# A change to a kernel

A Trainium2 kernel in raw Bass. Each change is traced through the code before it is run; then its result is given, and at the end why.

## The inputs

From the reference program:

~~~python
kernel_name = 'mk_xattn_seq_d1_seqx_r8_8bf6b4'
~~~

The reference program's inputs, by name, type and shape:

~~~text
x: float32 [8, 256, 256]
ctx_2048: float32 [8, 1601, 256]
mask_BxS2_bf1: bool [8, 1601]
L0_xattn_Wq: float32 [256, 256]
L0_xattn_Wk: float32 [256, 256]
L0_xattn_Wv: float32 [256, 256]
L0_xattn_Wo: float32 [256, 256]
L0_xattn_ln_gamma: float32 [256]
L0_xattn_ln_beta: float32 [256]
L0_xattn_gate: float32 [1]
~~~

## The kernel

This version passes the check below. Parts that the changes do not touch are left out, as marked.

~~~python
import struct
from contextlib import ExitStack
import numpy as np
import concourse.bass as bass
from concourse import mybir
ALU = mybir.AluOpType
ACT = mybir.ActivationFunctionType
AX = mybir.AxisListType
F32 = mybir.dt.float32
BF16 = mybir.dt.bfloat16
U8 = mybir.dt.uint8
F32R = mybir.dt.float32r
P = 128
B, T, S, D = 8, 256, 1601, 256
HEADS, HD = 16, 16
SCALE = HD ** -0.5
EPS = 1e-5
MASKED = -1e30
TC = T // P
DC = D // P
SC = -(-S // P)
SPAD = SC * P
SLAST = S - (SC - 1) * P
QUAD = 4
QUADS = HEADS // QUAD
STEPS = QUADS * SC
PARTS = 2
NEGS = 2
BLOCK = 32
TILE = P // 2
PAIRS = HEADS // 2
NEG_ROW = 2 * HD
MASK_ROW = NEG_ROW + NEGS
LOW_ROW = MASK_ROW + 1
ALL_ROWS = LOW_ROW + HD
K_ROWS = ((0, 0), (HD, 0), (LOW_ROW, 1))
Q_ROWS = ((0, 0), (HD, 1), (LOW_ROW, 0))
PIECES = 4
S_EVEN = S + S % 2
CUTS = [min(2 * -(-S_EVEN * p // (2 * PIECES)), S) for p in range(PIECES + 1)]
FIND = 512
BIG = S // FIND
TAIL = S - BIG * FIND
TAIL_EVEN = TAIL + TAIL % 2
BIG_FINDS = QUAD * TC * BIG
FINDS = BIG_FINDS + 2
LINKS = 4
PROBS = 4
WHOLE = 3
DMA = 16
AUDIO_DMAS = -(-SC // 4)
KHALF = 2
LEAD = 18
SEARCHES = sorted(
    ((SC * q - LEAD + n * SC // FINDS) % STEPS, q, n, (SC * q - LEAD + n * SC // FINDS < 0) * 1)
    for q in range(QUADS) for n in range(FINDS)
)
SEARCHES.sort(key=lambda f: (f[0], f[3], f[1], f[2]))
LAST_SEARCH = max(s for s, q, n, d in SEARCHES if q == QUADS - 1 and d == 0)
SIDES = {
    1: "XT0 XT1", 3: "O3- QT0", 5: "XT2 XT3", 7: "A0- XT4", 9: "XT5 QP0", 11: "QP1 ", 13: "XT6 K0",
    15: "K1", 17: "O0 K2", 19: "K3", 21: "F0-", 23: "F1-",
    25: "V0 V1", 27: "V2 V3", 29: "O1 V4", 31: "V5 V6", 33: "V7", 35: "V8", 37: "V9",
    39: "K4", 41: "K5", 43: "O2 K6", 45: "K7", 47: "V10", 49: "V11", 51: "V12",
}
def batch_ahead(name):
    if name.endswith("-"):
        return -1
    return 0 if name in ("O0", "O1", "O2", "", "", "") else 1
UNITS = [(step, name.strip("-").rstrip("0123456789"), int(name.strip("-").lstrip("XTKVQPOAFM")), batch_ahead(name))
         for step, names in sorted(SIDES.items()) for name in names.split()]
FIRST_ORDER = "QT0 QP0 QP1 XT0 XT1 XT2 XT3 XT4 XT5 XT6 K0 V0 V1 K1 V2 V3 K2 K3 V4 V5 V6 V7 V8 K4 K5 K6 K7 V9 V10 V11 V12".split()
FIRST_AT = {f"{u[1]}{u[2]}": at for at, u in enumerate(UNITS) if u[3] == 1}
FIRST_UNITS = [FIRST_AT[name] for name in FIRST_ORDER]
PER = {k: sum(u[1] == k for u in UNITS) for k in {u[1] for u in UNITS}}
FIRST_GROUPS = ((0, 4), (4, 8), (8, SC))
SECOND_DMAS = -(-SC // 2)
STATS_FROM = 20
EPS_STEP = STATS_FROM + SC + 1
REFINE_STEP = EPS_STEP + 2
MIXES = {}
for k in range(STEPS):
    straddles = k % 2 == 1 and k % SC == 0
    MIXES.setdefault((k - k % 2 + (4 if straddles else 2)) % STEPS, []).append(k)
MIXED_COPY = {2 * -(-SC * (q + 1) // 2) % STEPS: q for q in range(QUADS)}
FREE_STEP = LAST_SEARCH + 1
LAST_QUAD = SC * (QUADS - 1)
LAST_MIXES = {}
for k in range(STEPS):
    if k < FREE_STEP or k == LAST_QUAD - 1:
        at = k + (2 if k > 0 and k % SC == 0 else 1)
    elif k < LAST_QUAD:
        at = min(k + 2 + (LAST_QUAD - k) % 2, LAST_QUAD)
    else:
        at = min(k + 2 + (k - LAST_QUAD + 1) % 2, STEPS)
    LAST_MIXES.setdefault(at % STEPS, []).append(k)
LAST_MIXED_COPY = {SC * (q + 1) % STEPS: q for q in range(QUADS)}
def mixes(b, k):
    if k == 0:
        return [(b - 1, step) for step in (LAST_MIXES if b == B else MIXES)[k] if 0 <= b - 1 < B]
    return [(b, step) for step in (LAST_MIXES if b == B - 1 else MIXES).get(k, ()) if 0 <= b < B]
def mixed_copy(b, k):
    if k == 0:
        return (b - 1, QUADS - 1) if 0 <= b - 1 < B else None
    q = (LAST_MIXED_COPY if b == B - 1 else MIXED_COPY).get(k)
    return (b, q) if q is not None and 0 <= b < B else None
SCORE_BANKS, FOUND_BANKS, SIDE_BANKS = 2, 3, 2
HALVES = 2 * STEPS
def score_place(b, at):
    if b < B - 1 or at < 2 * FREE_STEP:
        return at % SCORE_BANKS
    return (at - 2 * FREE_STEP) % (SCORE_BANKS + FOUND_BANKS)
def last_score(b, at):
    for back in range(1, HALVES):
        n = at - back
        if score_place(b if n >= 0 else b - 1, n % HALVES) == score_place(b, at):
            return n
    return None
PE_ORDER = "fAfBf"
PAIR_DMAS = (2 + 2 * len(K_ROWS), 2 * len(K_ROWS))
Q_DMAS = 2 * len(Q_ROWS)
def first_slot(at):
    return FIRST_UNITS.index(at) % (SIDE_BANKS + SCORE_BANKS)
def last_first_unit(slot, at=None):
    before = FIRST_UNITS if at is None else FIRST_UNITS[:FIRST_UNITS.index(at)]
    return [first for first in before if first_slot(first) == slot][-1:]
def last_use(entries, at, banks, b):
    for back in range(0, 2):
        for n in range(at - 1 if back == 0 else len(entries) - 1, -1, -1):
            if n % banks == at % banks and 0 <= b - back + entries[n][3] < B:
                return n, -back
    return None
def xattn_kernel(nc, x, ctx, mask, wq, wk, wv, wo, gamma, beta, gate, out):
    with ExitStack() as stack:
        def sb(name, shape, dt=F32):
            return stack.enter_context(nc.sbuf_tensor(name, shape, dt))
        def ps(name, shape, dt=F32):
            return stack.enter_context(nc.psum_tensor(name, shape, dt))
        def sem(name):
            return stack.enter_context(nc.semaphore(name))
        q_scratch = nc.dram_tensor("q_scratch", (PARTS, KHALF, P, T), F32, kind="Internal").ap()
        neg_scratch = nc.dram_tensor("neg_scratch", (QUADS, BLOCK, P), F32, kind="Internal").ap()
        bias_scratch = nc.dram_tensor("bias_scratch", (B, SPAD), F32, kind="Internal").ap()
        scores = ps("scores", [P, SCORE_BANKS, 2 * T])
        found = ps("found", [P, FOUND_BANKS, 512])
        mixed = ps("mixed", [P, 512])
        sides = ps("sides", [P, SIDE_BANKS, 512])
# ... lines 148 to 217 left out
        rstd_ready = sem("rstd_ready")
        normed = sem("normed")
        audio_high = sem("audio_high")
        v_mask = sem("v_mask")
        audio_in = [sem(f"audio_in{g}") for g in range(AUDIO_DMAS)]
        second_in = [sem(f"second_in{g}") for g in range(SECOND_DMAS)]
# ... lines 224 to 243 left out
        def wait(eng, semaphore, value):
            if value <= 0:
                return
            eng.wait_ge(semaphore, value)
        def wait_pair(eng, pair, times):
            eng.wait_ge(pair_in[pair], DMA * PAIR_DMAS[pair % 2] * times)
        def wait_quad(eng, q, times):
            for pair in (2 * q, 2 * q + 1):
                wait_pair(eng, pair, times)
        def exists(b):
            return 0 <= b < B
        def run_batches(eng, body):
            for b in range(-1, B + 1):
                body(b)
        def side_units(b, k):
            return [(u[1], u[2], b + u[3], at) for at, u in enumerate(UNITS)
                    if u[0] == k and b >= 0 and 0 <= b + u[3] < B]
        def first_unit(name):
            kind = name.rstrip("0123456789")
            return kind, int(name[len(kind):]), 0, FIRST_AT[name]
        def second_audio(g):
            if g < PROBS:
                return probs[:, g, DC * D:DC * D + 2 * D].rearrange("p (c d) -> p c d", d=D)
            return (residual, result, attn)[g - PROBS][:, :, :]
        def raw_audio(n, c):
            return second_audio(c // 2)[:, c % 2, :] if n == 1 else audio[:, c, :]
        def audio_loaded(n, c):
            return (second_in[c // 2], DMA) if n == 1 else (audio_in[c // 4], DMA * (n if n > 1 else 1))
        def groups_of(n):
            if n == 0:
                return [(m, lo, hi) for m, (lo, hi) in enumerate(FIRST_GROUPS)]
            return [(len(FIRST_GROUPS) + n - 1, 0, SC)]
        def is_first(n, at):
            return n == 0 and UNITS[at][3] == 1
        def side_bank(at, n):
            if not is_first(n, at):
                return sides[:, at % SIDE_BANKS, :]
            slot = first_slot(at)
            return sides[:, slot, :] if slot < SIDE_BANKS else scores[:, slot - SIDE_BANKS, :]
        def searches(b, k):
            return [(b + d, q, n, at) for at, (s, q, n, d) in enumerate(SEARCHES)
                    if s == k and 0 <= b + d < B]
        def find_of(n):
            if n >= BIG_FINDS:
                return 1 - n % 2, 0, BIG
            par, piece, c, pair = 1 - n % 2, n // 2 % BIG, n // (2 * BIG) % TC, n // (2 * BIG * TC)
            return 2 * pair + par, c, piece
        def row_tiles(b, k):
            found_first = [find_of(n)[0] % 2 for _, _, n, _ in searches(b, k)][:1] or [1]
            return (1 - found_first[0], found_first[0])
        def score_bank(b, at):
            place = score_place(b, at)
            return scores[:, place, :] if place < SCORE_BANKS else found[:, place - SCORE_BANKS, :]
        def parts_of_k(n, half):
            return k_first if n == 0 and half == 1 else k_parts
        def audio_places(index):
            group, i = divmod(index, DC)
            whole = audio_t[:, index % WHOLE, :]
            if index < PER["XT"] - 1:
                return whole, (slice(0, P), i, slice(4 * P * group, 4 * P * (group + 1)))
            return (whole[:, 0:DC * SLAST].rearrange("p (i s) -> p i s", i=DC),
                    (slice(0, P), slice(0, DC), slice(P * (SC - 1), S)))
        def split_audio(engine, index):
            whole, where = audio_places(index)
            engine.tensor_tensor(audio_lo[where], whole, audio_hi[where].bitcast(F32),
                                 ALU.subtract).then_inc(audio_low, 1)
        def project(out, stationary, moving):
            products = [(i, a, b) for i in range(DC) for a, b in ((0, 0), (0, 1), (1, 0))]
            for at, (i, a, b) in enumerate(products):
                mm = nc.tensor.matmul(out, stationary(a, i), moving(b, i),
                                      start=(at == 0), stop=(at == len(products) - 1))
            return mm
        def weight_bank(n):
            return (found[:, 1, :], found[:, 2, :], scores[:, 0, :], found[:, 0, :])[n]
        def normalise(engine, n, c):
            rows = P if c < SC - 1 else SLAST
            engine.tensor_scalar(audio[0:rows, c, :], raw_audio(n, c)[0:rows], mean_var[0:rows, c, 0:1],
                                 rstd[0:rows, c:c + 1],
                                 ALU.subtract, ALU.mult).then_inc(normed, 1)
        block = stack.enter_context(nc.Block())
        def load_audio(sp, b, groups=range(AUDIO_DMAS)):
            wait(sp, full["XT"], PER["XT"] * b)
            for g in groups:
                if g < AUDIO_DMAS - 1:
                    sp.dma_start(audio[:, 4 * g:4 * g + 4, :],
                                 ctx[b, 4 * P * g:4 * P * (g + 1), :].rearrange("(c p) d -> p c d", p=P))\
                      .then_inc(audio_in[g], DMA)
                else:
                    sp.dma_start(audio[0:SLAST, SC - 1, :], ctx[b, (SC - 1) * P:S, :])\
                      .then_inc(audio_in[g], DMA)
        def load_second(sp):
            for g in range(SECOND_DMAS):
                if g < SECOND_DMAS - 1:
                    sp.dma_start(second_audio(g), ctx[1, 2 * P * g:2 * P * (g + 1), :].rearrange("(c p) d -> p c d", p=P))\
                      .then_inc(second_in[g], DMA)
                else:
                    sp.dma_start(second_audio(g)[0:SLAST, 0, :], ctx[1, (SC - 1) * P:S, :]).then_inc(second_in[g], DMA)
        def load_text(sp, b):
            wait(sp, full["QT"], b)
            sp.dma_start(text[:, :, :], x[b].rearrange("(c p) d -> p c d", p=P)).then_inc(text_in, DMA)
        @block.sync
        def _(sp):
            def load_weight(n):
                sp.dma_start(w_in[:, n], (wk, wv, wq, wo)[n].rearrange("(c p) d -> p c d", p=P))\
                  .then_inc(w_loaded[n], DMA)
            sp.dma_start(mask_u8[:, :], mask).then_inc(mask_in, DMA)
            load_audio(sp, 0, [0])
            load_weight(2)
            load_text(sp, 0)
            load_audio(sp, 0, range(1, AUDIO_DMAS))
            for n in (0, 1):
                load_weight(n)
            load_weight(3)
            load_second(sp)
            sp.wait_ge(bias_ready, 1)
            sp.dma_start(bias_scratch, bias).then_inc(bias_stored, DMA)
            def load_q(n):
# ... lines 361 to 367 left out
                if n == 0:
                    sp.wait_ge(pool_ready, 1)
                for par in range(2):
                    for row, part in Q_ROWS:
                        first = TILE * par + row
                        sp.dma_start(q_rows[first:first + HD, n % 2].bitcast(F32),
                                     q_scratch[part].rearrange("h (s j d) t -> j d (h s) t", j=2, d=HD)[par])\
                          .then_inc(q_in, DMA)
            def load_k(n, q):
                wait(sp, k_low, PER["K"] * n + PIECES * (q // 2 + 1))
                wait(sp, scores_full, HALVES * (n - 1) + 2 * SC * (q + 1))
                if n == 0:
                    sp.wait_ge(ones_ready, q + 1)
                for par in range(2):
                    row = TILE * par + MASK_ROW
                    sp.dma_start(k_rows[row:row + 1, 2 * q:2 * q + 2, :].bitcast(F32),
                                 bias_scratch[n:n + 1, :].unsqueeze(1).broadcast_to([1, 2, SPAD]))\
                      .then_inc(pair_in[2 * q], DMA)
                for j in range(QUAD):
                    frm = P // 2 * (q % 2) + HD * j
                    for row, part in K_ROWS:
                        first = TILE * (j % 2) + row
                        sp.dma_start(k_rows[first:first + HD, 2 * q + j // 2, 0:S].bitcast(F32),
                                     parts_of_k(n, q // 2)[frm:frm + HD, part, 0:S].bitcast(F32))\
                          .then_inc(pair_in[2 * q + j // 2], DMA)
            def load_neg(n, q):
                sp.wait_ge(max_turned, QUADS * n + q + 1)
                wait(sp, neg_in[q], 2 * DMA * n)
                sp.dma_start(neg_scratch[q].rearrange("r (i t) -> i r t", i=P // BLOCK), neg_turned[:, :])                  .then_inc(neg_stored[q], DMA)
                sp.wait_ge(neg_stored[q], DMA * (n + 1))
                rows = neg_scratch[q].rearrange("(p a s) t -> a p (s t)", a=2, s=2 * TC)
                for par in range(2):
                    row = TILE * par + NEG_ROW
                    sp.dma_start(q_rows[row:row + NEGS, n % 2, 2 * q:2 * q + 2, :].bitcast(F32)
                                   .rearrange("p h t -> p (h t)"), rows[par, 0:NEGS]).then_inc(neg_in[q], DMA)
            sp.wait_ge(bias_stored, DMA)
            def body(b):
# ... lines 405 to 426 left out
                if b == 0:
                    sp.wait_ge(normed, 2 * SC)
                if exists(b):
                    wait(sp, taken["F"], PER["F"] * b)
# ... lines 431 to 442 left out
        def _(pe):
            pe.wait_ge(ident_ready, 1)
            def transpose_weight(n):
                pe.wait_ge(w_loaded[n], DMA)
                for i in range(DC):
                    for o in range(DC):
                        mm = nc.tensor.transpose(weight_bank(n)[:, D * i + P * o:D * i + P * (o + 1)],
                                                 w_in[:, n, o, P * i:P * (i + 1)], ident[:, :])
                mm.then_inc(full["W"], 1)
            def transpose_mask():
                pe.wait_ge(mask_f_ready, 1)
                for c in range(SC):
                    mm = nc.tensor.transpose(found[:, 0, B * c:B * (c + 1)], mask_f[:, P * c:P * (c + 1)],
                                             ident[0:B, 0:B])
                mm.then_inc(full["MT"], 1)
            def free_first(at):
                _, kind, index, _ = UNITS[at]
                pe.wait_ge(k_low if kind == "K" else taken[kind], index + 1)
            def free_side(b, at):
# ... lines 462 to 467 left out
                if b == 0 and (last is None or last[1] < 0):
                    for first in last_first_unit(at % SIDE_BANKS):
                        free_first(first)
                elif last is not None:
                    _, kind, index, d = UNITS[last[0]]
                    pe.wait_ge(taken[kind], PER[kind] * (b + last[1] + d - (kind == "K")) + index + 1)
            def unit(kind, index, n, at):
# ... lines 475 to 494 left out
                elif kind == "XT":
                    if index < PER["XT"] - 1:
                        group, i = divmod(index, DC)
                        pe.wait_ge(normed, SC * n + 4 * group + 4)
                        for c in range(4):
                            mm = nc.tensor.transpose(side[:, P * c:P * (c + 1)],
                                                     audio[:, 4 * group + c, P * i:P * (i + 1)], ident[:, :])
                    else:
                        pe.wait_ge(normed, SC * (n + 1))
                        for i in range(DC):
                            mm = nc.tensor.transpose(side[:, P * i:P * i + SLAST],
# ... lines 506 to 538 left out
            def score(b, k, half):
# ... lines 540 to 546 left out
                if b == 0 and at < SCORE_BANKS:
                    for first in last_first_unit(SIDE_BANKS + at):
                        free_first(first)
                if c == 0 and half == 0:
                    pe.wait_ge(neg_in[q], 2 * DMA * (b + 1))
                first = TILE * row_tiles(b, k)[half]
                for j in range(2):
                    mm = nc.tensor.matmul(score_bank(b, at)[:, T * j:T * (j + 1)],
                                          k_rows[first:first + ALL_ROWS, 2 * q + j, P * c:P * (c + 1)],
                                          q_rows[first:first + ALL_ROWS, b % 2, 2 * q + j, :],
                                          start=True, stop=True)
                mm.then_inc(scores_full, 1)
            def find(b, body_b, q, n, at):
# ... lines 560 to 571 left out
                j, c, piece = find_of(n)
                first = TILE * (j % 2)
                rows = slice(first, first + ALL_ROWS)
                bank = found[:, at % FOUND_BANKS, :]
                if piece < BIG:
                    pair = 2 * q + j // 2
# ... lines 578 to 585 left out
                                              start=True, stop=True)
                mm.then_inc(found_full, 1)
            def mix(b, k):
                q, c = divmod(k, SC)
                pe.wait_ge(probs_ready, HALVES * b + 2 * k + 2)
                if c == 0:
                    wait(pe, mixed_taken, QUADS * b + q)
                if q == 0:
                    pe.wait_ge(taken["V"], SC * b + c + 1)
                if q == 0 and c == 0:
                    pe.wait_ge(v_mask, b + 1)
                tiles = row_tiles(b, k)
                for j in range(QUAD):
                    at = 2 * tiles.index(j % 2) + j // 2
                    mm = nc.tensor.matmul(mixed[32 * j:32 * j + HD + 1, 0:T], v_rows[:, b % 2, c, QUAD * q + j, :],
                                          probs[:, k % PROBS, T * at:T * (at + 1)],
                                          start=(c == 0), stop=(c == SC - 1))
                mm.then_inc(mixed_done, 1)
            def body(b):
                for k in range(STEPS):
                    finds = iter(searches(b, k))
                    for what in PE_ORDER + "f" * FINDS:
                        if what in "AB" and exists(b):
                            score(b, k, "AB".index(what))
                        if what == "f":
                            search = next(finds, None)
                            if search is not None:
                                batch, q, n, at = search
                                find(batch, b, q, n, at)
                    for of, step in mixes(b, k):
                        mix(of, step)
                    for kind, index, n, at in side_units(b, k):
                        free_side(b, at)
                        unit(kind, index, n, at)
            def setup():
                transpose_mask()
                transpose_weight(2)
                for name in FIRST_ORDER:
                    if name == "XT2":
                        transpose_weight(0)
                        transpose_weight(1)
                    if name == "V4":
                        pe.wait_ge(taken["MT"], 1)
                        transpose_weight(3)
                    kind, index, n, at = first_unit(name)
                    free_side(-1, at)
                    unit(kind, index, n, at)
                pe.wait_ge(dve_ready, 1)
            setup()
            run_batches(pe, body)
        @block.scalar
        def _(act):
            act.dma_start(gamma_c[:, :], gamma.rearrange("(c p) -> p c", p=P),
                          allow_slow_non_contiguous=True).then_inc(consts_in, DMA)
            act.dma_start(beta_c[:, :], beta.rearrange("(c p) -> p c", p=P),
                          allow_slow_non_contiguous=True).then_inc(consts_in, DMA)
            act.dma_start(gate_c[:, :], gate.partition_broadcast(P)).then_inc(consts_in, DMA)
            act.wait_ge(mask_in, DMA)
            act.wait_ge(mask_pad, 1)
            nc.scalar.activation(mask_f[:, 0:S], mask_u8[:, :], ACT.Copy).then_inc(mask_f_ready, 1)
            act.wait_ge(mask_f_ready, 1)
            nc.scalar.activation(bias, mask_f[:, :], ACT.Copy, bias=MASKED, scale=-MASKED)\
                .then_inc(bias_ready, 1)
            act.wait_ge(consts_in, 3 * DMA)
            nc.scalar.activation(tanh_gate[:, :], gate_c[:, :], ACT.Tanh).then_inc(gate_ready, 1)
            def take_weight(n, count):
                act.wait_ge(full["W"], count)
                to = w_hi[:, n] if n < 2 else w_t[:, n - 2]
                nc.scalar.activation(to.rearrange("p i o -> p (i o)"), weight_bank(n), ACT.Copy)\
                    .then_inc(taken["W"], 1)
            def take_mask():
                act.wait_ge(full["MT"], 1)
                nc.scalar.activation(mask_t[:, :, :].rearrange("p c b -> p (c b)"), found[:, 0, 0:SC * B],
                                     ACT.Copy).then_inc(taken["MT"], 1)
            def take(kind, index, n, at):
                side = side_bank(at, n)
                if kind == "XT":
                    act.wait_ge(full["XT"], PER["XT"] * n + index + 1)
                    wait(act, audio_low, PER["XT"] * n + max(index + 1 - WHOLE, 0))
                    last_unit = index == PER["XT"] - 1
                    if not last_unit:
                        group, i = divmod(index, DC)
                        spans = [(i, 4 * P * group, 4 * P, 0)]
                    else:
                        spans = [(i, P * (SC - 1), SLAST, P * i) for i in range(DC)]
                    for i, to, width, frm in spans:
                        whole = audio_t[:, index % WHOLE, SLAST * i * last_unit:SLAST * i * last_unit + width]
                        for tile in (whole, audio_hi[:, i, to:to + width])[:2 if n == 0 else 1]:
                            last = nc.scalar.activation(tile, side[:, frm:frm + width], ACT.Identity,
                                                        bias=beta_c[:, i:i + 1], scale=gamma_c[:, i:i + 1])
                    last.then_inc(taken["XT"], 1)
                elif kind == "QT":
                    act.wait_ge(full["QT"], n + 1)
                    nc.scalar.activation(text_t[:, :, :].rearrange("p i t -> p (i t)"), side[:, 0:DC * T],
                                         ACT.Copy).then_inc(taken["QT"], 1)
                elif kind == "QP":
                    act.wait_ge(full["QP"], PER["QP"] * n + index + 1)
                    wait(act, q_stored, DMA * n)
                    nc.scalar.activation(q_parts[:, 0, T * index:T * (index + 1)], side[:, 0:T], ACT.Copy, scale=SCALE)\
                        .then_inc(q_high, 1)
                elif kind == "K":
                    half, piece = divmod(index, PIECES)
                    act.wait_ge(full["K"], PER["K"] * n + index + 1)
                    lo, hi = CUTS[piece], CUTS[piece + 1]
                    if n == 0:
                        if index == PIECES:
                            act.wait_ge(bias_stored, DMA)
                        nc.scalar.activation(parts_of_k(n, half)[:, 0, lo:hi], side[:, 0:hi - lo], ACT.Copy)\
                            .then_inc(k_high, 1)
                    else:
                        act.wait_ge(k_low, PER["K"] * n + index - 1)
                        nc.scalar.activation(k_whole[:, piece % 2, 0:hi - lo], side[:, 0:hi - lo], ACT.Copy)\
                            .then_inc(taken["K"], 1)
                elif kind == "V":
                    act.wait_ge(full["V"], PER["V"] * n + index + 1)
                    if index == 0 and n == 0:
                        act.wait_ge(taken["MT"], 1)
                    if index == 0 and n == 1:
                        for q in (2, 3):
                            wait_quad(act, q, 1)
                    if index == 0:
                        wait(act, mixed_done, STEPS * (n - 1))
                    rows = P if index < SC - 1 else SLAST
                    nc.scalar.activation(v_rows[0:rows, n % 2, index, :, 0:HD],
                                         side[0:rows, 0:D].rearrange("p (h d) -> p h d", d=HD),
                                         ACT.Copy, scale=mask_t[0:rows, index, n:n + 1]).then_inc(taken["V"], 1)
                elif kind == "A":
                    act.wait_ge(full["A"], n + 1)
                    nc.scalar.activation(attn_t[:, :, :].rearrange("p m t -> p (m t)"), side[:, :], ACT.Copy)\
                        .then_inc(taken["A"], 1)
            def body(b):
                for k in range(STEPS):
                    if b == 0 and k == 0:
                        act.wait_ge(normed, SC + 2 * PROBS)
                    if exists(b):
                        wait(act, mixed_done, STEPS * b + k - PROBS + 1)
                        for half in range(2):
                            at = 2 * k + half
                            act.wait_ge(scores_full, HALVES * b + at + 1)
                            nc.scalar.activation(probs[:, k % PROBS, 2 * T * half:2 * T * (half + 1)],
                                                 score_bank(b, at), ACT.Exp)\
                                .then_inc(probs_ready, 1)
                    for unit in side_units(b, k):
                        take(*unit)
            def setup():
                take_mask()
                take_weight(2, 1)
                act.wait_ge(dve_ready, 1)
                for name in FIRST_ORDER:
                    if name == "XT2":
                        take_weight(0, 2)
                        take_weight(1, 3)
                    if name == "V4":
                        take_weight(3, 4)
                    take(*first_unit(name))
            setup()
            run_batches(act, body)
        @block.vector
        def _(dve):
            nc.vector.memset(mask_f[:, S:SPAD], 0.0).then_inc(mask_pad, 1)
            nc.vector.memset(audio_hi[:, :, S:S_EVEN].bitcast(F32), 0.0).then_inc(even_pad, 1)
            nc.vector.memset(audio_lo[:, :, S:S_EVEN].bitcast(F32), 0.0).then_inc(even_pad, 1)
            nc.vector.memset(mean_var[:, :, :], 1.0)
            nc.vector.memset(minus_half[:, :], -0.5)
            nc.vector.memset(neg_parts[:, :].bitcast(F32), 0.0)
            for buf in range(2):
                nc.vector.memset(v_rows[64:P, buf, SC - 1], 0.0)
            nc.vector.memset(mixed[:, :], 0.0).then_inc(dve_ready, 1)
            dve.wait_ge(dve_ready, 1)
            dve.wait_ge(ident_ready, 1)
            def search(b, q, n, at):
                quad = QUADS * b + q
                j, c, piece = find_of(n)
                dve.wait_ge(found_full, FINDS * quad + n + 1)
                bank = found[:, at % FOUND_BANKS, :]
                if piece < BIG:
                    row = TC * (2 * (j % 2) + j // 2) + c
                    last = nc.vector.tensor_reduce(piece_max[:, q % 2, row, piece:piece + 1], bank[:, 0:FIND],
                                                   AX.X, ALU.max)
                else:
                    first = 2 * TC * (j % 2)
                    last = nc.vector.tensor_reduce(
                        piece_max[:, q % 2, first:first + 2 * TC, piece],
                        bank[:, 0:2 * TC * TAIL_EVEN].rearrange("p (i s) -> p i s", s=TAIL_EVEN)[:, :, 0:TAIL],
                        AX.X, ALU.max)
                last.then_inc(found_taken, 1)
            def split_max(b, q, link):
                quad = QUADS * b + q
                if link == 0:
                    dve.wait_ge(found_taken, FINDS * (quad + 1))
                    nc.vector.tensor_reduce(neg_max[:, :], piece_max[:, q % 2], AX.X, ALU.max, negate=True)\
                        .then_inc(max_chain, 1)
                    return
                dve.wait_ge(max_chain, (LINKS - 1) * quad + link)
# ... lines 780 to 789 left out
            def chained(nb, nq):
                return nb == B - 1 or nb == 0 and nq == 0
            def split_weights():
                for n in range(2):
                    dve.wait_ge(taken["W"], n + 2)
                    nc.vector.tensor_tensor(w_lo[:, n].rearrange("p i o -> p (i o)"), weight_bank(n),
                                            w_hi[:, n].rearrange("p i o -> p (i o)").bitcast(F32),
                                            ALU.subtract).then_inc(w_low, 1)
            def take(kind, index, n, at):
                side = side_bank(at, n)
                if kind == "K" and n == 0:
                    dve.wait_ge(k_high, index + 1)
                    half, piece = divmod(index, PIECES)
                    lo, hi = CUTS[piece], CUTS[piece + 1]
                    parts = parts_of_k(n, half)
                    nc.vector.tensor_tensor(parts[:, 1, lo:hi], side[:, 0:hi - lo],
                                            parts[:, 0, lo:hi].bitcast(F32), ALU.subtract)\
                        .then_inc(k_low, 1)
                elif kind == "QP":
                    dve.wait_ge(q_high, PER["QP"] * n + index + 1)
                    part = slice(T * index, T * (index + 1))
                    nc.vector.scalar_tensor_tensor(q_parts[:, 1, part], side[:, 0:T], SCALE, q_parts[:, 0, part].bitcast(F32),
                                                   ALU.mult, ALU.subtract).then_inc(taken["QP"], 1)
                elif kind == "O":
                    quad = QUADS * n + index
                    if quad == 0:
                        dve.wait_ge(normed, 2 * SC)
                    dve.wait_ge(full["O"], quad + 1)
                    sums = side[:, 0:TC * P].rearrange("p (c j e) -> p c j e", c=TC, j=QUAD)
                    nc.vector.reciprocal(inv_sum[:, :, :], sums[:, :, :, HD]).then_inc(inverted, 1)
                    dve.wait_ge(inverted, quad + 1)
                    width = QUAD * HD
                    nc.vector.tensor_tensor(
                        attn[:, :, width * index:width * (index + 1)].rearrange("p c (j d) -> p c j d", j=QUAD),
                        sums[:, :, :, 0:HD],
                        inv_sum[:, :, :].unsqueeze(3).broadcast_to([P, TC, QUAD, HD]),
                        ALU.mult).then_inc(taken["O"], 1)
                elif kind == "XT" and n == 0:
                    dve.wait_ge(taken["XT"], index + 1)
                    split_audio(nc.vector, index)
                elif kind == "F":
                    dve.wait_ge(full["F"], PER["F"] * n + index + 1)
                    dve.wait_ge(residual_in, DMA * (n + 1))
                    if n == 0:
                        dve.wait_ge(gate_ready, 1)
                    wait(dve, stored, DMA * n)
                    nc.vector.scalar_tensor_tensor(
                        result[:, index, :], side[:, 0:D], tanh_gate[:, 0:1], residual[:, index, :], ALU.mult, ALU.add)\
                        .then_inc(taken["F"], 1)
            def statistics(n, c):
                if c % 4 == 0 or n == 1:
                    dve.wait_ge(*audio_loaded(n, c))
                rows = P if c < SC - 1 else SLAST
                nc.vector.bn_stats(bn[0:rows, c, :], raw_audio(n, c)[0:rows]).then_inc(stats, 1)
            def aggregate(n, c):
                rows = P if c < SC - 1 else SLAST
                dve.wait_ge(stats, SC * n + c + 1)
                nc.vector.bn_aggr(mean_var[0:rows, c, :], bn[0:rows, c, :]).then_inc(moments, 1)
            def add_eps(group, lo, hi, done):
                dve.wait_ge(moments, done)
                nc.vector.tensor_scalar(var_eps[:, lo:hi], mean_var[:, lo:hi, 1], EPS, None, ALU.add)\
                    .then_inc(eps_added, 1)
            def refine(link, group, lo, hi):
                y, t = rstd0[:, lo:hi], [newton[:, i, lo:hi] for i in range(2)]
                if link == 0:
                    dve.wait_ge(powered, group + 1)
                    nc.vector.tensor_tensor(t[0], y, y, ALU.mult).then_inc(newton_chain, 1)
                    return
                dve.wait_ge(newton_chain, 2 * group + link)
                if link == 1:
                    nc.vector.scalar_tensor_tensor(t[1], var_eps[:, lo:hi], -0.5, t[0], ALU.mult, ALU.mult)\
                        .then_inc(newton_chain, 1)
                else:
                    nc.vector.scalar_tensor_tensor(rstd[:, lo:hi], t[1], 1.5, y, ALU.add, ALU.mult)\
                        .then_inc(rstd_ready, 1)
            def gather(n, lo, hi):
                for c in range(lo, hi):
                    statistics(n, c)
                    if c > lo:
                        aggregate(n, c - 1)
                aggregate(n, hi - 1)
            def centre(group, lo, hi):
                for link in range(3):
                    refine(link, group, lo, hi)
                dve.wait_ge(rstd_ready, group + 1)
                for c in range(lo, hi):
                    normalise(nc.vector, 0, c)
            def normalisation(n, k):
                if not exists(n) or n == 1:
                    return []
                pieces = []
                if k == STATS_FROM:
                    wait(dve, normed, SC * n)
                if STATS_FROM <= k < STATS_FROM + SC:
                    pieces.append(lambda: statistics(n, k - STATS_FROM))
                if STATS_FROM < k <= STATS_FROM + SC:
                    pieces.append(lambda: aggregate(n, k - STATS_FROM - 1))
                if k == EPS_STEP:
                    pieces.append(lambda: add_eps(*groups_of(n)[0], SC * (n + 1)))
                if k == REFINE_STEP:
                    pieces += [lambda i=i: refine(i, *groups_of(n)[0]) for i in range(2)]
                if k == REFINE_STEP + 1:
                    pieces.append(lambda: refine(2, *groups_of(n)[0]))
                return pieces
            def setup():
                first, second, third = groups_of(0)
                gather(0, *first[1:])
                add_eps(*first, first[2])
                centre(*first)
                gather(0, *second[1:])
                add_eps(*second, second[2])
                take(*first_unit("QP0"))
                gather(0, *third[1:])
                add_eps(*third, third[2])
                take(*first_unit("QP1"))
                centre(*second)
                centre(*third)
                take(*first_unit("XT0"))
                take(*first_unit("XT1"))
                split_weights()
                take(*first_unit("XT2"))
                take(*first_unit("XT3"))
                take(*first_unit("K0"))
                for name in ("XT4", "XT5", "XT6", "K1", "K2", "K3"):
                    take(*first_unit(name))
                dve.wait_ge(normed, SC)
                gather(1, 0, SC)
                add_eps(*groups_of(1)[0], 2 * SC)
                for name in ("K4", "K5", "K6", "K7"):
                    take(*first_unit(name))
                for link in range(3):
                    refine(link, *groups_of(1)[0])
            setup()
            def body(b):
                for k in range(STEPS):
                    pieces = normalisation(b + 2, k)
                    for nb, nq, n, at in searches(b, k):
                        search(nb, nq, n, at)
                        if n == FINDS - 1:
                            split_max(nb, nq, 0)
                            if chained(nb, nq):
                                for link in range(1, LINKS):
                                    split_max(nb, nq, link)
                        elif n < LINKS - 1 and QUADS * nb + nq > 0:
                            of, quad = nb - (nq == 0), (nq - 1) % QUADS
                            if not chained(of, quad):
                                split_max(of, quad, n + 1)
                        if pieces:
                            pieces.pop(0)()
                    for unit in side_units(b, k):
                        take(*unit)
                    if mixed_copy(b, k):
                        of, q = mixed_copy(b, k)
                        quad = QUADS * of + q
                        dve.wait_ge(mixed_done, STEPS * of + SC * (q + 1))
                        wait(dve, full["O"], quad)
                        nc.vector.tensor_copy(mixed_sb[:, :], mixed[:, 0:T]).then_inc(mixed_taken, 1)
                    for piece in pieces:
                        piece()
            run_batches(dve, body)
        @block.gpsimd
        def _(pool):
            nc.gpsimd.memset(ident[:, :], 0.0).then_inc(ident0, 1)
            pool.wait_ge(ident0, 1)
            nc.gpsimd.affine_select(out=ident[:, :], in_=ident[:, :], compare_op=ALU.not_equal, fill=1.0,
                                    base=0, pattern=[[-1, P]], channel_multiplier=1).then_inc(ident_ready, 1)
            pool.wait_ge(ident_ready, 1)
            nc.gpsimd.memset(q_rows[:, :, :, :].rearrange("p a h t -> p (a h t)").bitcast(F32), 1.0)\
                .then_inc(pool_ready, 1)
            pool.wait_ge(pool_ready, 1)
            def clear_negs(n, pars=range(2)):
                for par in pars:
                    rows = slice(TILE * par + NEG_ROW, TILE * par + NEG_ROW + NEGS)
                    nc.gpsimd.memset(q_rows[rows, n % 2].rearrange("p h t -> p (h t)").bitcast(F32), 0.0)\
                        .then_inc(q_cleared, 1)
                    pool.wait_ge(q_cleared, 2 * n + par + 1)
            def ones_of_k(q):
                nc.gpsimd.memset(k_rows[:, 2 * q:2 * q + 2, :].rearrange("p h s -> p (h s)").bitcast(F32), 1.0)\
                    .then_inc(ones_ready, 1)
                pool.wait_ge(ones_ready, q + 1)
            def power(group, lo, hi):
                pool.wait_ge(eps_added, group + 1)
                nc.gpsimd.tensor_tensor(rstd0[:, lo:hi], var_eps[:, lo:hi], minus_half[:, lo:hi], ALU.pow)\
                    .then_inc(powered, 1)
                pool.wait_ge(powered, group + 1)
            def mask_columns(n):
                if n == 1:
                    for q in (2, 3):
                        wait_quad(pool, q, 1)
                wait(pool, mixed_done, STEPS * (n - 1))
                nc.gpsimd.tensor_copy(v_rows[:, n % 2, :, :, HD],
                                      mask_t[:, :, n:n + 1].broadcast_to([P, SC, HEADS])).then_inc(v_mask, 1)
            def split_k(n, index):
                half, piece = divmod(index, PIECES)
                lo, hi = CUTS[piece], CUTS[piece + 1]
                pool.wait_ge(taken["K"], PER["K"] * (n - 1) + index + 1)
                if piece == 0:
                    for q in (range(2) if n == 1 and half == 0 else (2 * (1 - half), 2 * (1 - half) + 1)):
                        wait_quad(pool, q, n + half)
                whole = k_whole[:, piece % 2, 0:hi - lo]
                nc.gpsimd.tensor_copy(k_parts[:, 0, lo:hi], whole).then_inc(k_high, 1)
                pool.wait_ge(k_high, PER["K"] * n + index + 1)
                nc.gpsimd.tensor_tensor(k_parts[:, 1, lo:hi], whole, k_parts[:, 0, lo:hi].bitcast(F32),
                                        ALU.subtract).then_inc(k_low, 1)
                pool.wait_ge(k_low, PER["K"] * n + index + 1)
            def body(b):
                n = b + 1
                if exists(n) and n > 0:
                    wait(pool, scores_full, HALVES * (n - 1))
                    pool.wait_ge(normed, SC * (n + 1))
                    if n == 1:
                        pool.wait_ge(max_turned, 1)
                    clear_negs(n)
                    for u in range(PER["XT"]):
                        pool.wait_ge(taken["XT"], PER["XT"] * n + u + 1)
                        whole, where = audio_places(u)
                        nc.gpsimd.tensor_copy(audio_hi[where], whole).then_inc(audio_high, 1)
                        pool.wait_ge(audio_high, PER["XT"] * (n - 1) + u + 1)
                        split_audio(nc.gpsimd, u)
                    pool.wait_ge(audio_low, PER["XT"] * (n + 1))
                    for index in range(PIECES):
                        split_k(n, index)
                if n == 0:
                    pool.wait_ge(taken["MT"], 1)
                if exists(n):
                    mask_columns(n)
                if n == 0:
                    for q in range(1, QUADS):
                        ones_of_k(q)
                if exists(b + 2):
                    group, lo, hi = groups_of(b + 2)[0]
                    power(group, lo, hi)
                    pool.wait_ge(rstd_ready, group + 1)
                    if n == 0:
                        pool.wait_ge(taken["XT"], PER["XT"])
                    for c in range(SC):
                        normalise(nc.gpsimd, b + 2, c)
                        if c % 3 == 2 and n > 0:
                            pool.wait_ge(normed, SC * (b + 2) + c + 1)
                            split_k(n, PIECES + c // 3)
                elif exists(n):
                    for index in range(PIECES, PER["K"]):
                        split_k(n, index)
            first, second, third = groups_of(0)
            clear_negs(0, [0])
            power(*first)
            clear_negs(0, [1])
            power(*second)
            power(*third)
            ones_of_k(0)
            run_batches(pool, body)
_INS = ["x", "ctx_2048", "mask_BxS2_bf1", "L0_xattn_Wq", "L0_xattn_Wk", "L0_xattn_Wv", "L0_xattn_Wo",
        "L0_xattn_ln_gamma", "L0_xattn_ln_beta", "L0_xattn_gate"]
def kernel(**inputs):
    import concourse.bacc as bacc
    from concourse.bass_utils import run_bass_kernel_spmd
    nc = bacc.Bacc("TRN2", target_bir_lowering=False, num_devices=1)
    arrays, args = {}, []
    for name in _INS:
        a = np.ascontiguousarray(inputs[name])
        arrays[f"in_{name}"] = a
        args.append(nc.dram_tensor(f"in_{name}", a.shape, mybir.dt.from_np(a.dtype), kind="ExternalInput").ap())
    out = nc.dram_tensor("out_dram", (B, T, D), F32, kind="ExternalOutput").ap()
    xattn_kernel(nc, *args, out)
    r = run_bass_kernel_spmd(nc, [arrays], core_ids=[0])
    return r.results[0]["out_dram"]
~~~

## The check

Each version is built for the chip and then run in the instruction-level simulator with its race detector on. The run must end, and the outputs must be finite and agree with the reference within bounds. A version can fail by a data race, a semaphore race, a deadlock, NaN or inf, wrong values, a read of memory that it has not written, or a refusal by the build. The simulator fills memory that was never written with NaN and refuses most reads of bytes that still belong to an earlier tile. The race detector takes semaphore waits and drains, with what follows from them, as order. Queue order serves between TensorE's matmuls and transposes, except in the row-tile case below; on another engine it does not order a compute instruction's write after an earlier compute instruction's read, whatever the distance. It also counts as data races, when nothing orders them, two engines on one PSUM bank and 32-partition quadrant, reads included; two matmuls from different row tiles of one tiling mode into one bank and quadrant; and two Pool instructions in which different Q7 cores both read or both write the same 16 partitions, the cores being counted from each operand's start partition. A wait on an engine's compute instruction covers its earlier compute instructions. Most reads of SBUF or PSUM bytes last written under another tensor's name are refused, padding included.

## Change 1, to the kernel above

~~~diff
--- before.py
+++ after.py
@@ -69,7 +69,7 @@
     return 0 if name in ("O0", "O1", "O2", "", "", "") else 1
 UNITS = [(step, name.strip("-").rstrip("0123456789"), int(name.strip("-").lstrip("XTKVQPOAFM")), batch_ahead(name))
          for step, names in sorted(SIDES.items()) for name in names.split()]
-FIRST_ORDER = "QT0 QP0 QP1 XT0 XT1 XT2 XT3 XT4 XT5 XT6 K0 V0 V1 K1 V2 V3 K2 K3 V4 V5 V6 V7 V8 K4 K5 K6 K7 V9 V10 V11 V12".split()
+FIRST_ORDER = "QT0 XT0 XT1 QP0 QP1 XT2 XT3 K0 V0 V1 XT4 XT5 XT6 V2 V3 K1 V4 V5 K2 K3 V6 V7 V8 V9 V10 V11 V12 K4 K5 K6 K7".split()
 FIRST_AT = {f"{u[1]}{u[2]}": at for at, u in enumerate(UNITS) if u[3] == 1}
 FIRST_UNITS = [FIRST_AT[name] for name in FIRST_ORDER]
 PER = {k: sum(u[1] == k for u in UNITS) for k in {u[1] for u in UNITS}}
@@ -624,7 +624,7 @@
                     if name == "XT2":
                         transpose_weight(0)
                         transpose_weight(1)
-                    if name == "V4":
+                    if name == "K4":
                         pe.wait_ge(taken["MT"], 1)
                         transpose_weight(3)
                     kind, index, n, at = first_unit(name)
@@ -735,7 +735,7 @@
                     if name == "XT2":
                         take_weight(0, 2)
                         take_weight(1, 3)
-                    if name == "V4":
+                    if name == "K4":
                         take_weight(3, 4)
                     take(*first_unit(name))
             setup()
@@ -898,19 +898,16 @@
                 centre(*first)
                 gather(0, *second[1:])
                 add_eps(*second, second[2])
-                take(*first_unit("QP0"))
                 gather(0, *third[1:])
                 add_eps(*third, third[2])
-                take(*first_unit("QP1"))
                 centre(*second)
+                for name in ("XT0", "XT1"):
+                    take(*first_unit(name))
+                split_weights()
                 centre(*third)
-                take(*first_unit("XT0"))
-                take(*first_unit("XT1"))
-                split_weights()
-                take(*first_unit("XT2"))
-                take(*first_unit("XT3"))
-                take(*first_unit("K0"))
-                for name in ("XT4", "XT5", "XT6", "K1", "K2", "K3"):
+                for name in ("QP0", "QP1"):
+                    take(*first_unit(name))
+                for name in ("XT2", "XT3", "K0", "XT4", "XT5", "XT6", "K1", "K2", "K3"):
                     take(*first_unit(name))
                 dve.wait_ge(normed, SC)
                 gather(1, 0, SC)
@@ -957,8 +954,8 @@
             nc.gpsimd.memset(q_rows[:, :, :, :].rearrange("p a h t -> p (a h t)").bitcast(F32), 1.0)\
                 .then_inc(pool_ready, 1)
             pool.wait_ge(pool_ready, 1)
-            def clear_negs(n, pars=range(2)):
-                for par in pars:
+            def clear_negs(n):
+                for par in range(2):
                     rows = slice(TILE * par + NEG_ROW, TILE * par + NEG_ROW + NEGS)
                     nc.gpsimd.memset(q_rows[rows, n % 2].rearrange("p h t -> p (h t)").bitcast(F32), 0.0)\
                         .then_inc(q_cleared, 1)
@@ -1014,6 +1011,8 @@
                 if exists(n):
                     mask_columns(n)
                 if n == 0:
+                    pool.wait_ge(normed, SC)
+                    clear_negs(0)
                     for q in range(1, QUADS):
                         ones_of_k(q)
                 if exists(b + 2):
@@ -1030,13 +1029,9 @@
                 elif exists(n):
                     for index in range(PIECES, PER["K"]):
                         split_k(n, index)
-            first, second, third = groups_of(0)
-            clear_negs(0, [0])
-            power(*first)
-            clear_negs(0, [1])
-            power(*second)
-            power(*third)
             ones_of_k(0)
+            for group in groups_of(0):
+                power(*group)
             run_batches(pool, body)
 _INS = ["x", "ctx_2048", "mask_BxS2_bf1", "L0_xattn_Wq", "L0_xattn_Wk", "L0_xattn_Wv", "L0_xattn_Wo",
         "L0_xattn_ln_gamma", "L0_xattn_ln_beta", "L0_xattn_gate"]
~~~

### Trace

1. The hunks, in order.
 - `FIRST_ORDER` is permuted. This alters `FIRST_UNITS` and many first units' slots, index % 4: slots 0 and 1 are `sides`, slots 2 and 3 are `scores[0]` and `scores[1]`.
 - On PE, `transpose_weight(3)` moves from "V4" to "K4" (`found[0]`, `taken["MT"]`).
 - On ACT, `take_weight(3, 4)` moves likewise.
 - DVE `setup` is reordered: the QP takes go after `centre(*third)`, and the XT0/XT1 takes and `split_weights()` go before it.
 - `clear_negs` loses `pars`.
 - Pool's `body(-1)` gains a wait on `normed` for SC = 13, then `clear_negs(0)`.
 - The Pool preamble becomes `ones_of_k(0)`, then three `power` calls.

2. The new slots.
 - Slot 0: QT0, QP1, V0, XT6, V4, V6, V10, K5.
 - Slot 1: XT0, XT2, V1, V2, V5, V7, V11, K6.
 - Slot 2: XT1, XT3, XT4, V3, K2, V8, V12, K7.
 - Slot 3: QP0, K0, XT5, K1, K3, V9, K4.
 - The total is 8 + 8 + 8 + 7 = 31, the same names as before.

3. Does PE's order deadlock with ACT and DVE?
 - XT0 and XT1 need `normed` 4, from `centre(*first)`.
 - QP1 reuses QT0's slot, released by ACT.
 - `split_weights` waits for `taken["W"]` 2 and 3, which ACT gives after XT0, XT1, QP0 and QP1. These need only PE output and `dve_ready`; ACT's QP take waits on `q_stored` for 0.
 - XT2 needs `normed` 8, and `centre(*second)` precedes the XT0 take on DVE. No cycle appears up to this point.

4. The middle and the end.
 - K0 takes QP0's slot and needs `taken["QP"]` 1. DVE gives it after `centre(*third)`, which depends only on Pool's third `power`.
 - XT5 takes K0's slot and needs `k_low` 1; DVE takes K0 before XT4, so that value arrives.
 - XT6 on ACT waits for `audio_low` 7 - 3 = 4, that is XT0 to XT3, all earlier on DVE.
 - K3 needs K1's `k_low` 2, and DVE takes K1 right after XT6.
 - K4 takes V9's slot, K5 V10's, K6 V11's and K7 V12's, all released by ACT. No cycle is printed.

5. Pool: can the new wait hang?
 - The three `power` calls precede `run_batches`, so `normed` reaches 13 from DVE without Pool's `body(-1)`. `taken["MT"]` comes at ACT's start.
 - `clear_negs(0)` waits for `q_cleared` 1 and 2, the right values for n = 0.
 - Its memsets start at partitions 32 and 96, rows 32-33 and 96-97 of `q_rows`; `load_q` writes rows 0-31 and 35-50 of each tile, which are disjoint.
 - The full memset of `q_rows` was waited through `pool_ready`, which closes the core conflict and the write order. The later wait for `find` or `load_q` on `q_cleared` is in left-out lines.

6. Batch 0's handover of the banks: `score` at places 0 and 1 calls `free_first` for slots 2 and 3, now K7 (`k_low` 8) and K4 (`k_low` 5). The sides' last units are K5 and K6, awaited through `last_first_unit(at % SIDE_BANKS)`. These follow the new list by computation and close.

7. Now `scores[0]` itself, which has a user before any first unit: `weight_bank(2)` is `scores[:, 0, :]`. PE runs `transpose_weight(2)` and ACT reads that bank in `take_weight(2, 1)`, then increments `taken["W"]`. Which unit writes `scores[0]` next?
 - Before the change it was QP1, index 2, behind QP0. QP0 multiplies by the transposed text, so the weight and text taken by ACT are its inputs.
 - Now it is XT1, index 2, behind only QT0 and XT0.

8. What orders XT1 after ACT's read?
 - The printed XT branch waits only `pe.wait_ge(normed, SC * n + 4 * group + 4)`, that is `normed` 4.
 - That comes from DVE's `centre(*first)`, which depends on `rstd_ready`, Pool's `powered`, DVE's `eps_added` and `audio_in`. No link passes through ACT's weight copy.
 - `last_first_unit(2, at)` is empty for XT1, as no earlier first unit has slot 2. XT0's slot 1 is empty too, and QT0's slot 0 likewise.
 - The earlier PE wait on `mask_f_ready` precedes ACT's copy, so it does not cover it.
 - `taken["QT"]`, which ACT would give after the copy, is first needed by QP0, index 3, after XT1.
 - Lines 462-467 of `free_side` and 475-494 of `unit` are left out. The printed lines hold no order here.

9. The consequence: PE's transpose into `scores[0]` can overlap ACT's `activation` from `scores[0]`, the same bank on all quadrants. The Trainium skill's PSUM page says that any two different engines on one bank and quadrant collide, without arbitration. It is also an unordered write after a read. That XT1 arrives late through layer-norm latency is timing and not order.

10. A second place: `found[0]`.
 - ACT's `take_weight(3, 4)` is now before K4, and the PE waits after it (V9, V10, V11, V12 through K4 to K7) are on ACT reads issued before it. Formerly V8 and later releases covered it.
 - The first `find` into `found[0]` therefore needs a PE wait that covers that read, its own or an earlier one, such as `taken["W"]` 4. Lines 560-571 of `find` are left out, so this stays open and is not counted as certain.

11. Operands: no new one has a new type or engine. `audio_hi`, `k_first`, `w_hi` and `w_lo` keep their writers. The sizes are unchanged.

12. Weighing. Deadlock closes by steps 3 to 5, and the `q_rows` accesses on Pool close. The finding is XT1 writing `scores[0]` while ACT may still read the query weight there, with no printed wait between; `found[0]` is a second, weaker one. A left-out wait on `taken["W"]` would close the first, so the forecast of a data race is held moderately.

Verdict before the run: it fails with a data race (chance of passing: 43 in 100).

### Result

The version failed with a data race.

~~~text
PsumBankConflict: PSUM bank conflict (core 0): PE WRITE(scores) and the earlier Activation READ(scores) both use PSUM bank 0, partitions 0-31, and nothing orders them: the earlier instruction is Activation instruction #8 and engine PE is only synchronized with Activation instructions through #4.
Prior Instruction I-9629 : ACT Activation wait:S[full_W]>=1 out=[dt.float32@w_t_set:[[1024, 128], [1, 512]]] in=[dt.float32@scores_set:[[1024, 128], [1, 512]], 0, 1, 0] func=ActivationFunctionType.Copy  update:S[taken_W]++1
Current Instruction I-968 :  PE Matmult wait:S[normed]>=4 out=[dt.float32@scores_set:[[1024, 128], [1, 128]]] in=[dt.float32@ident_set:[[128, 128], [1, 128]], dt.float32@audio_set+128:[[3328, 128], [1, 128]]] start_tensor_calc=True stop_tensor_calc=True is_transpose=True tile_size=(128, 128) tile_position=(0, 0) 
~~~

## Trying a fix

Steps 7 to 9 found it: I-968 is XT1's transpose (`normed` 4), and I-9629 is the copy of `scores[0]` that gives `taken["W"]` 1. PE must wait for that. Step 10's `found[0]` needs `taken["W"]` 4; step 5's `q_cleared` lost its printed cover, `ones_of_k(0)`, so 2 is awaited.

~~~diff
--- before.py
+++ after.py
@@ -625,4 +625,6 @@
                         transpose_weight(0)
                         transpose_weight(1)
+                    if name == "XT1":
+                        pe.wait_ge(taken["W"], 1)
                     if name == "K4":
                         pe.wait_ge(taken["MT"], 1)
@@ -632,4 +634,6 @@
                     unit(kind, index, n, at)
                 pe.wait_ge(dve_ready, 1)
+                pe.wait_ge(taken["W"], 4)
+                pe.wait_ge(q_cleared, 2)
             setup()
             run_batches(pe, body)
~~~

The wait before XT1 puts ACT's read first, and ACT gives that count before any first unit, so no cycle arises. At the end of `setup`, ACT reaches `take_weight(3, 4)` and Pool reaches `clear_negs(0)` without PE's `body`, so both waits end. Later increments follow the counted ones. The left-out lines of `find`, `unit` and `load_q` may still hide an order that the old sequence supplied, which keeps some doubt. Chance of passing: 80 in 100.

The patched version failed with a data race.

~~~text
RaceCondition: Serialization hazard (Pool instruction with Q7 core 2 writing SBUF partitions 32-47 then Pool instruction with Q7 core 0 writing SBUF partitions 32-47): the earlier instruction is Pool instruction #13 and engine Pool is only synchronized with Pool instructions through #12 when the current instruction issues; two Q7 cores both reading, or both writing, the same 16 SBUF partitions at the same time can corrupt data and hang the Pool engine (seen on trn2 hardware). Make the Pool engine wait for the earlier instruction's completion before it issues the current one.
Earlier instruction:
I-15176 :  PL TensorCopy wait:S[taken_MT]>=1 out=[dt.float32@v_rows_set+16:[[7072, 128], [17, 208]]] in=[dt.float32@mask_t_set:[[104, 128], [8, 13], [0, 16]]]  update:S[v_mask]++1
Current instruction:
[cut]
~~~

### A second try, on top of the first

The first fault is gone; another that it hid now shows. The cause given for the first message stands. The earlier instruction, I-15176, is `mask_columns(0)`: a copy to `v_rows` from partition 0, so core 2 writes partitions 32-47. The current instruction is cut. By the code it is the first memset of `clear_negs(0)`, which starts at partition 32, so core 0 writes 32-47. The change moved `clear_negs(0)` behind that copy. The wait on `normed` 13 between them is met by DVE, so Pool stays synchronized only through #12, the third `power`, while the copy is #13. Pool must wait for `v_mask` 1 before the memsets. The memset from 96 follows under the same wait, and `clear_negs` itself awaits both before `ones_of_k`. Later batches await Pool's own `normed` first.

~~~diff
--- before.py
+++ after.py
@@ -1017,4 +1017,5 @@
                 if n == 0:
                     pool.wait_ge(normed, SC)
+                    pool.wait_ge(v_mask, 1)
                     clear_negs(0)
                     for q in range(1, QUADS):
~~~

`mask_columns(0)` raises `v_mask` to 1 without help from PE's `body`, so the wait ends, and it puts the copy's cores before the memsets' cores. Pool's next increment of `v_mask` comes after this wait, so it cannot race with it. No space or count changes. The remaining risk is an order that the old preamble supplied to left-out lines, such as `load_q` or `find`, and that this message still hid. Chance of passing: 84 in 100.

The patched version passed the check.

The pass confirms both reported races as cured by the waits on `taken["W"]` 1 and `v_mask` 1; the patched version was not run on a chip. Not proven by that pass: `taken["W"]` 4 and `q_cleared` 2. "Step 10's `found[0]` needs" is too firm: it guesses at left-out lines of `find`, and so does the wait on `q_cleared` 2. Both may be surplus order. That #12 is the third `power` is a reading; the message names no such instruction.

## Why change 1 failed

The PSUM page and the check ask for order between two engines on one bank and quadrant. Before, slot 2 first held QP1, behind QP0, whose inputs are ACT's copies; its wait for them is in left-out lines of `unit`. That page measures wrong reads and an error for such an overlap, so on a chip an overlap could give wrong weights; it was not run there. Second rule: between two of its instructions in which different Q7 cores both read or both write the same 16 partitions, Pool needs a wait that covers the earlier one, or an explicit drain; formerly `clear_negs(0)` preceded `mask_columns(0)` and was awaited.

The trace in hindsight. Steps 7 and 8 decided it, and the first result names their pair.

Two claims are false. Step 4 says that `centre(*third)`, after which DVE releases QP0's slot, "depends only on Pool's third `power`". On DVE it stands behind `split_weights()`, which waits for `taken["W"]` 2 and 3, and the QP0 take also waits for `q_high` 1. The finding of no cycle survives, since PE transposes those weights before XT2, ahead of K0.

Step 5 says that the wait on `pool_ready` "closes the core conflict", and step 12 repeats that Pool closes. Both miss `mask_columns(0)`, which stands just before: its cores 2 and 6 write partitions 32-47 and 96-111, where core 0 writes in the two memsets. The second run reported the first of these overlaps, once the first race was gone.

Step 8's first need of `taken["QT"]` rested on left-out lines of `unit`. Step 10's doubt about `found[0]` rested on left-out lines of `find`; the patched version adds a wait at the end of `setup`, so its pass does not settle whether one was missing.

To carry over. When a reordering of units reassigns PSUM slots, find for each bank the setup use before its first unit, and check that the new first writer is ordered after the read of that setup result, by its own wait, by an earlier wait on its engine, or by what follows from these. When a Pool instruction moves, check which Q7 cores the Pool instructions around its new place use on the same partitions, where no wait that covers the earlier one, and no drain, stands between.
